# A change to a kernel

A Trainium2 kernel in raw Bass for eight cores. Each change is traced through the code before it is run; then its result is given, and at the end why.

## The inputs

From the reference program:

~~~python
kernel_name = 'mk_prb_d1_jaxref_1024_a08d0b'
def setup_inputs(seed: int = 0):
    np.random.seed(seed)
    _w = jnp.asarray
    def _L0_attn_setup():
        import jax, jax.numpy as jnp
        import numpy as np
        NUM_HEADS = 16
        PAD_ID = 0.0
        key = jax.random.key(seed)
        ks = jax.random.split(key, 9)
        B, T, C = (2, 2048, 1024)
        x = jax.random.normal(ks[0], (B, T, C), dtype=jnp.float32)
        lim = (6.0 / (C + C)) ** 0.5
        def w(k):
            return jax.random.uniform(k, (C, C), dtype=jnp.float32, minval=-lim, maxval=lim)
        def b(k):
            return jax.random.uniform(k, (C,), dtype=jnp.float32)
        return {'x': x, 'wq_w': w(ks[1]), 'wq_b': b(ks[2]), 'wk_w': w(ks[3]), 'wk_b': b(ks[4]), 'wv_w': w(ks[5]), 'wv_b': b(ks[6]), 'wo_w': w(ks[7]), 'wo_b': b(ks[8])}
    _L0_attn_in = _L0_attn_setup()
    def _L0_ffn_setup():
        import jax, jax.numpy as jnp
        import numpy as np
        B, S, D_MODEL, D_HIDDEN = (4, 2048, 1024, 4096)
        def act_quant(x):
            scale = 127.0 / jnp.clip(jnp.max(jnp.abs(x), axis=-1, keepdims=True), 1e-05)
            return jnp.clip(jnp.round(x * scale), -128, 127) / scale
        def weight_quant(w):
            scale = 1.0 / jnp.clip(jnp.mean(jnp.abs(w)), 1e-05)
            return jnp.clip(jnp.round(w * scale), -1, 1) / scale
        def bit_linear(x, w):
            xq = x + jax.lax.stop_gradient(act_quant(x) - x)
            wq = w + jax.lax.stop_gradient(weight_quant(w) - w)
            return jnp.einsum('bsd,hd->bsh', xq, wq)
        def depthwise_conv1d(x_bcl, w, b):
            y = jax.lax.conv_general_dilated(x_bcl, w, window_strides=(1,), padding=[(1, 1)], dimension_numbers=('NCH', 'OIH', 'NCH'), feature_group_count=x_bcl.shape[1])
            return y + b[None, :, None]
        key = jax.random.key(seed)
        ks = jax.random.split(key, 5)
        lim1 = 1.0 / np.sqrt(D_MODEL)
        lim2 = 1.0 / np.sqrt(D_HIDDEN)
        limc = 1.0 / np.sqrt(3.0)
        return {'x': jax.random.normal(ks[0], (B, S, D_MODEL), dtype=jnp.float32), 'w1': jax.random.uniform(ks[1], (D_HIDDEN, D_MODEL), jnp.float32, -lim1, lim1), 'conv_w': jax.random.uniform(ks[2], (D_HIDDEN, 1, 3), jnp.float32, -limc, limc), 'conv_b': jax.random.uniform(ks[3], (D_HIDDEN,), jnp.float32, -limc, limc), 'w2': jax.random.uniform(ks[4], (D_MODEL, D_HIDDEN), jnp.float32, -lim2, lim2)}
    _L0_ffn_in = _L0_ffn_setup()
    _d = {
        "L0_attn_x": _L0_attn_in["x"],
        "L0_attn_wq_w": _L0_attn_in["wq_w"],
        "L0_attn_wq_b": _L0_attn_in["wq_b"],
        "L0_attn_wk_w": _L0_attn_in["wk_w"],
        "L0_attn_wk_b": _L0_attn_in["wk_b"],
        "L0_attn_wv_w": _L0_attn_in["wv_w"],
        "L0_attn_wv_b": _L0_attn_in["wv_b"],
        "L0_attn_wo_w": _L0_attn_in["wo_w"],
        "L0_attn_wo_b": _L0_attn_in["wo_b"],
        "L0_ffn_w1": _L0_ffn_in["w1"],
        "L0_ffn_conv_w": _L0_ffn_in["conv_w"],
        "L0_ffn_conv_b": _L0_ffn_in["conv_b"],
        "L0_ffn_w2": _L0_ffn_in["w2"],
    }
    _x0 = _d["L0_attn_x"]
    _d["L0_attn_x"] = jax.random.normal(jax.random.fold_in(jax.random.key(seed), 1), (8, 2048, 1024), dtype=_x0.dtype)
    del _x0
    return _d
~~~

## The kernel

This version passes the check below. Parts that the changes do not touch are left out, as marked.

~~~python
import numpy as np
import ml_dtypes
from contextlib import ExitStack
import concourse.bass as bass
import concourse.mybir as mybir
from concourse.bass_utils import run_bass_kernel_spmd
from concourse.alu_op_type import AluOpType as OP
F32 = mybir.dt.float32
BF16 = mybir.dt.bfloat16
AF = mybir.ActivationFunctionType
AX = mybir.AxisListType.X
T, C, H, DH, DF = 2048, 1024, 16, 64, 4096
NT = T // 128
NCH = C // 128
NJC = DF // 128
NHP = H // 2
QB = 512
NQB = T // QB
# ... lines 19 to 26 left out
NP = 5
NB1 = 4
def _build():
    nc = bass.Bass("TRN2", target_bir_lowering=False)
    def din(name, shape, dt=F32):
# ... lines 32 to 38 stand in the diff
    bv_d = din("bv", (128, 8)); bob_d = din("bob", (128, C))
    cwe_d = din("cwe", (128, 192)); ones128_d = din("ones128", (128, 128))
    idf_d = din("identf", (128, 128))
    idb_d = din("identb", (128, 128), BF16)
    out_d = nc.dram_tensor("out", [T, C], F32, kind="ExternalOutput").ap()
    w1q_d = nc.dram_tensor("w1q_stage", [NJC, 128, 1024], BF16, kind="Internal").ap()
    w2q_d = nc.dram_tensor("w2q_stage", [DF, C], BF16, kind="Internal").ap()
    res_d = nc.dram_tensor("res_stage", [T, C], F32, kind="Internal").ap()
    st = ExitStack()
    E = st.enter_context
    semn, cnt = {}, {}
    def sem(name):
        if name not in semn:
            semn[name] = E(nc.semaphore(name))
            cnt[name] = 0
        return semn[name]
# ... lines 55 to 57 left out
    def val(name):
        sem(name); return cnt[name]
    identf = E(nc.sbuf_tensor("identf_s", [128, 128], F32))
    identb = E(nc.sbuf_tensor("identb_s", [128, 128], BF16))
    ones128 = E(nc.sbuf_tensor("ones128_s", [128, 128], F32))
# ... lines 63 to 70 left out
    keep = E(nc.sbuf_tensor("keep", [128, 16], F32))
# ... lines 72 to 82 left out
    tiny = E(nc.sbuf_tensor("tiny", [128, 16], F32))
# ... lines 84 to 89 left out
    A = att.enter_context
    xnT = A(nc.sbuf_tensor("xnT", [128, NCH * 2048], BF16))
    xnTv = xnT.ap().rearrange("p (c t) -> p c t", c=NCH)
    wv_sb = A(nc.sbuf_tensor("wv_sb", [128, 2 * 4096], BF16))
    wqk = A(nc.sbuf_tensor("wqk", [128, 4 * 1024], BF16))
# ... lines 95 to 99 left out
    qbuf = A(nc.sbuf_tensor("qbuf", [128, 2 * 1024], BF16))
    kT = A(nc.sbuf_tensor("kroll", [128, 2 * 2048], BF16))
    kTv = kT.ap().rearrange("p (s t) -> p s t", s=2)
    qz = A(nc.sbuf_tensor("qz", [128, 4 * 1024], BF16))
    v_sb = A(nc.sbuf_tensor("v_sb", [128, NT * H * 65], BF16))
    v_v = v_sb.ap().rearrange("p (t h d) -> p t h d", t=NT, h=H)
    probs = A(nc.sbuf_tensor("probs", [128, NP * 1024], BF16))
    cn = A(nc.sbuf_tensor("cn", [128, 2 * 512], BF16))
    cnv = cn.ap().rearrange("p (s q d) -> p s q d", s=2, q=4)
    psV = A(nc.psum_tensor("psV", [128, 1024], F32))
    psQ = A(nc.psum_tensor("psQ", [128, 1024], F32))
    psS = A(nc.psum_tensor("psS", [128, 2048], F32))
# ... lines 112 to 114 left out
    def w_src(ch):
        if ch < W1CH:
            r, h = ch // 4, ch % 4
            return w1_d[r * 128:(r + 1) * 128, h * 1024:(h + 1) * 1024]
        return w2_d[(ch - W1CH) * 128:(ch - W1CH + 1) * 128, :]
    NW = W1CH + W2CH
    NIT = NHP * NQB
    NSTEP = NIT * NT
    jobs = []
# ... lines 124 to 130 stand in the diff
    for n in range(NT):
        strm_items += [("w", ch) for ch in range(5 * n, min(5 * n + 5, NW))]
# ... lines 133 to 141 stand in the diff
    ready_x, ready_m = {}, 0
    acc = 0.0
    for kind, n in strm_items:
        for part in range(parts[kind]):
            pos = acc + weight[kind] * part / parts[kind]
            i = free_steps[int(pos / total_w * len(free_steps))]
            step_strm[i].append((kind, n, part))
            if kind == "x" and part == 3:
                ready_x[n] = i
            if kind == "m" and part == 0:
# ... lines 152 to 194 stand in the diff
    jobs.append(("t", NIT - 1, 0))
    jidx = {j: n for n, j in enumerate(jobs)}
    NJOB = len(jobs)
    J_QKV = max(n for n, j in enumerate(jobs) if j[0] in "kqv") + 1
    J_X = max(n for n, j in enumerate(jobs) if j[0] == "x") + 1
    pv_at = {i: [] for i in range(-1, NSTEP + 1)}
    for g in range(NSTEP):
        late = {0: 2, 1: 1, 2: 1}.get(g % NT, 0)
        pv_at[g + 1 + late].append(g)
# ... lines 204 to 210 stand in the diff
        return strm[:, b * 1024:(b + 1) * 1024]
    def a_sync(q):
        for i in range(NT):
            b = i % 8
            if i >= 8:
# ... lines 216 to 218 left out
        def z_store(ch):
            b = ch % 2
            q.wait_ge(sem("wqv"), ch + 1)
            src = qbuf[:, b * 1024:(b + 1) * 1024]
            if ch < W1CH:
                r, h = ch // 4, ch % 4
# ... lines 225 to 227 left out
            else:
                dst = w2q_d[(ch - W1CH) * 128:(ch - W1CH + 1) * 128, :]
            q.dma_start(out=dst, in_=src).then_inc(sem(f"wqst{b}"), 16)
        for n, (kind, m) in enumerate(loads):
# ... lines 232 to 236 left out
                        in_=src).then_inc(sem(f"sm_l{b}"), 16)
            if n >= 4 and loads[n - 4][0] == "z":
                z_store(loads[n - 4][1])
        for ch in range(NW - 4, NW):
            z_store(ch)
# ... lines 242 to 255 stand in the diff
            g.wait_ge(sem("pq_pe"), jidx[("q", 4 * (hp - 2) + 3, 0)] + 1)
            g.dma_start(out=wqk[:, o + 1024:o + 2048], in_=wk_d[hp]).then_inc(
                sem(f"wk_l{hp % 2}"), 16)
            g.dma_start(out=wqk[:, o:o + 1024], in_=wq_d[hp]).then_inc(
                sem(f"wq_l{hp % 2}"), 16)
    on("gpsimd", a_gload)
    def a_scalar_consts(s):
        s.dma_start(out=identb[:], in_=idb_d[:]).then_inc(sem("cstb"), 16)
# ... lines 264 to 267 left out
        ]:
            s.dma_start(out=dst, in_=src).then_inc(sem("cst"), 16)
    on("scalar", a_scalar_consts)
    CST = 16 * 8
    def a_scalar(s):
# ... lines 273 to 287 left out
        def tile_evac(i):
            for half in range(2):
                n = 2 * i + half
                s.wait_ge(sem("ln_t"), n + 1)
                s.activation(out=xnTv[:, 4 * half:4 * half + 4, i * 128:(i + 1) * 128],
# ... lines 293 to 295 left out
        for i in range(NT):
# ... lines 297 to 299 left out
        tile_evac(NT - 1)
        for i in range(NSTEP):
            s.wait_ge(sem("p_s"), i + 1)
            if i >= NP:
                s.wait_ge(sem("p_pv"), i - NP + 1)
            s.activation(out=probs[:, (i % NP) * 1024:(i % NP + 1) * 1024],
                         in_=psS[:, (i % 2) * 1024:(i % 2 + 1) * 1024],
                         func=AF.Exp, scale=0.125, bias=-B0).then_inc(sem("p_e"), 1)
# ... lines 308 to 314 stand in the diff
            for half in range(2):
                n = 2 * i + half
                if n >= 4:
                    t.wait_ge(sem("ln_e"), n - 3)
                for j in range(4):
                    c = 4 * half + j
                    mm = t.matmul(psS[:, (n % 4) * 512 + j * 128:(n % 4) * 512 + (j + 1) * 128],
                                  qbuf[:, b * 1024 + c * 128:b * 1024 + (c + 1) * 128],
                                  identb[:], start=True, stop=True)
                mm.then_inc(sem("ln_t"), 1)
        def piece(job, p):
            kind, a, b = job
            if p == 0 and jidx[job] >= 2:
                t.wait_ge(sem("pq_ev"), jidx[job] - 1)
            ps = slot(job)
            if kind == "k":
                if p == 0:
                    t.wait_ge(sem(f"wk_l{a % 2}"), 16 * (a // 2 + 1))
                    if a == 0:
                        t.wait_ge(sem("ln_e"), 8 * (b + 1))
                o = (a % 2) * 2048 + 1024 + p * 128
                mm = t.matmul(ps, wqk[:, o:o + 128], xnTv[:, p, b * 512:(b + 1) * 512],
                              start=(p == 0), stop=(p == 7))
            elif kind == "q":
                hp, qb = a // NQB, a % NQB
                if p == 0:
                    t.wait_ge(sem(f"wq_l{hp % 2}"), 16 * (hp // 2 + 1))
                    if hp == 0:
                        t.wait_ge(sem("ln_e"), 8 * (qb + 1))
                o = (hp % 2) * 2048 + p * 128
                mm = t.matmul(ps, wqk[:, o:o + 128], xnTv[:, p, qb * 512:(qb + 1) * 512],
                              start=(p == 0), stop=(p == 7))
            elif kind == "v":
                if p == 0:
# ... lines 349 to 356 stand in the diff
                for j in range(4):
                    mm = t.matmul(ps[:, j * 128:(j + 1) * 128], cnv[:, a % 2, j, :], identb[:],
                                  start=True, stop=True)
            elif kind == "x":
                t.wait_ge(sem("xq_w"), a + 1)
                for j in range(4):
                    o = (a % 2) * 1024 + (4 * b + j) * 128
                    mm = t.matmul(ps[:, j * 128:(j + 1) * 128], qbuf[:, o:o + 128], identb[:],
                                  start=True, stop=True)
            else:
                t.wait_ge(sem("ws_r"), 1)
                mm = t.matmul(ps[:, 0:2], ones128[:], tiny[:, 2:4], start=True, stop=True)
            if p == last_piece[kind]:
                mm.then_inc(sem("pq_pe"), 1)
        def scores(g):
            it, kc = divmod(g, NT)
            hp = it // NQB
            if g == 0:
                t.wait_ge(sem("ln_e"), 2 * NT)
            if g >= 2:
                t.wait_ge(sem("p_e"), g - 1)
            if kc == 0:
                t.wait_ge(sem("pq_ev"), jidx[("q", it, 0)] + 1)
            if it % NQB == 0 and kc % 4 == 0:
                t.wait_ge(sem("pq_ev"), jidx[("k", hp, kc // 4)] + 1)
            for hh in range(2):
                mm = t.matmul(psS[:, (g % 2) * 1024 + hh * 512:(g % 2) * 1024 + (hh + 1) * 512],
                              kTv[:, hp % 2, kc * 128:(kc + 1) * 128],
                              qz[:, (it % 4) * 1024 + hh * 512:(it % 4) * 1024 + (hh + 1) * 512],
                              start=True, stop=True)
            mm.then_inc(sem("p_s"), 1)
        def pv(g):
            it, kc = divmod(g, NT)
# ... lines 390 to 396 stand in the diff
                for qt in range(4):
                    o = (g % NP) * 1024 + hh * 512 + qt * 128
                    mm = t.matmul(psV[:, hh * 512 + qt * 65:hh * 512 + (qt + 1) * 65],
                                  probs[:, o:o + 128], v_v[:, kc, 2 * hp + hh, :],
                                  start=(kc == 0 and qt == 0), stop=(kc == NT - 1),
                                  skip_group_check=True)
            mm.then_inc(sem("p_pv"), 1)
        for i in range(NT):
            tile_transpose(i)
            if i >= 1:
                for job in head_after[i]:
                    for p in range(8):
                        piece(job, p)
        for job in head_after[NT]:
            for p in range(8):
                piece(job, p)
        scores(0)
        for i in range(NSTEP):
            if i + 1 < NSTEP:
                scores(i + 1)
            for job, p in step_pieces[i]:
                piece(job, p)
            for g in pv_at[i]:
# ... lines 420 to 426 stand in the diff
        v.wait_ge(sem("p0v"), 1)
        v.tensor_scalar(tiny[:, 0:1], tiny[:, 4:5], 2.0 ** -30, 1.0,
                        OP.add, OP.subtract).then_inc(sem("p0v"), 1)
        v.wait_ge(sem("p0v"), 2)
        v.tensor_scalar(tiny[:, 1:2], tiny[:, 0:1], 2.0 ** 30, None,
                        OP.mult).then_inc(sem("p0v"), 1)
        v.wait_ge(sem("p0v"), 3)
        v.tensor_scalar(meff[:], tiny[:, 1:2], M64, M32,
                        OP.mult, OP.add).then_inc(sem("p0v"), 1)
        v.wait_ge(sem("p0v"), 4)
        v.tensor_scalar(meffneg[:], meff[:], -1.0, None, OP.mult).then_inc(sem("p0v"), 1)
# ... lines 438 to 442 left out
        def stats(i):
# ... lines 444 to 452 left out
            v.tensor_scalar(keep[:, i:i + 1], xt[:, 0:1], mvar[:, 2 * i:2 * i + 1], 0.0,
                            OP.subtract, OP.not_equal)
        def rsqrt(p):
# ... lines 456 to 464 left out
            dep(v.tensor_tensor(w, r0, r0, OP.mult))
            v.wait_ge(sem("dv"), dv[0])
            dep(v.tensor_tensor(w, w, ve, OP.mult))
            v.wait_ge(sem("dv"), dv[0])
            dep(v.tensor_scalar(w, w, -0.5, 1.5, OP.mult, OP.add))
            v.wait_ge(sem("dv"), dv[0])
            dep(v.tensor_tensor(rstd[:, cols], r0, w, OP.mult))
            v.wait_ge(sem("dv"), dv[0])
            v.tensor_tensor(nmr[:, cols], negm[:, cols], rstd[:, cols],
                            OP.mult).then_inc(sem("ln_s"), 1)
        def evac(job):
            kind, a, b = job
            ps = slot(job)
            v.wait_ge(sem("pq_pe"), jidx[job] + 1)
            if kind == "k":
                if a >= 2:
                    v.wait_ge(sem("p_s"), 64 * (a - 1))
                v.tensor_scalar(kTv[:, a % 2, b * 512:(b + 1) * 512], ps, bkc[:, a:a + 1], None,
                                OP.add).then_inc(sem("pq_ev"), 1)
            elif kind == "q":
                hp, o = a // NQB, (a % 4) * 1024
                if a == 0:
                    v.wait_ge(sem("qz0"), 1)
                if a >= 4:
                    v.wait_ge(sem("p_s"), NT * (a - 3))
                v.tensor_scalar(qz[0:64, o:o + 512], ps[0:64, :], bqc[0:64, hp:hp + 1], None,
                                OP.add)
# ... lines 492 to 502 stand in the diff
                v.tensor_scalar(ctxv[:, hp, qb * 512:(qb + 1) * 512], ps, bvc[:, hp:hp + 1], None,
                                OP.add).then_inc(sem("pq_ev"), 1)
            elif kind == "x":
                v.tensor_copy(xqTv[:, 4 * b:4 * b + 4, a * 128:(a + 1) * 128],
                              ps.rearrange("p (c t) -> p c t", c=4)).then_inc(sem("pq_ev"), 1)
            else:
                v.tensor_scalar(mw[:], ps[:, 0:2], 1.0 / (C * DF), 1e-5,
                                OP.mult, OP.max).then_inc(sem("pq_ev"), 1)
                v.wait_ge(sem("pq_ev"), jidx[job] + 1)
                v.reciprocal(sw[:], mw[:])
                v.tensor_scalar(cws[:], cws[:], mw[:, 0:1], None, OP.mult)
                v.tensor_scalar(cwe[:], cwe[:], mw[:, 0:1], None,
                                OP.mult).then_inc(sem("wmv"), 1)
        def norm(it):
            s2 = it % 2
            v.wait_ge(sem("p_pv"), NT * (it + 1))
            if it >= 2:
                v.wait_ge(sem("pq_pe"), jidx[("t", it - 2, 0)] + 1)
# ... lines 521 to 524 left out
            for hh in range(2):
                acc_v = psV[:, hh * 512:hh * 512 + 260].rearrange("p (q d) -> p q d", q=4)
                v.wait_ge(sem("dv"), dv[0] - 1 + hh)
                v.tensor_tensor(cnv[:, s2, :, hh * 64:(hh + 1) * 64], acc_v[:, :, 0:64],
                                rden[:, 4 * hh:4 * hh + 4].unsqueeze(2).to_broadcast([128, 4, 64]),
                                OP.mult).then_inc(sem("cn_w"), 1)
# ... lines 531 to 533 left out
        def strm_task(kind, n, part):
# ... lines 535 to 538 left out
            elif kind == "x":
                xt = strm_slot((kind, n))
                if part == 0:
                    strm_wait((kind, n))
                    v.tensor_scalar(xt, xt, negm[:, n:n + 1], rstd[:, n:n + 1],
                                    OP.add, OP.mult).then_inc(sem("xq_a"), 1)
# ... lines 545 to 555 left out
                else:
                    v.wait_ge(sem("dv"), dv[0])
                    v.tensor_scalar(xt, xt, tiny[:, 9:10], meff[:, 0:1],
                                    OP.mult, OP.add).then_inc(sem("xq_a"), 1)
                    v.wait_ge(sem("xq_a"), 2 * n + 2)
                    if n < 2:
                        v.wait_ge(sem("ln_t"), 2 * NT)
                    else:
                        v.wait_ge(sem("pq_pe"), jidx[("x", n - 2, 1)] + 1)
                    xqv = v.tensor_scalar(qbuf[:, (n % 2) * 1024:(n % 2 + 1) * 1024], xt,
                                          meffneg[:, 0:1], tiny[:, 7:8], OP.add, OP.mult)
                    xqv.then_inc(sem("xq_w"), 1)
                    v.engine_nop().then_inc(sem("sm_done"), 1)
            elif kind == "m":
                v.wait_ge(sem("sm_done"), lidx[("w", NW - 1)] + 1)
                v.reduce_sum(tiny[:, 2:3], wsum[:, 0:W1CH], axis=AX)
                v.reduce_sum(tiny[:, 3:4], wsum[:, W1CH:NW], axis=AX).then_inc(sem("ws_r"), 1)
            else:
                wt = strm_slot((kind, n))
                if part == 0:
# ... lines 576 to 578 left out
                    v.tensor_scalar(wt, wt, sc, 1.0, OP.mult, OP.min).then_inc(sem("wz"), 1)
# ... lines 580 to 583 left out
                else:
                    v.wait_ge(sem("wz"), 2 * n + 2)
                    if n < 2:
                        v.wait_ge(sem("pq_pe"), J_X)
                    else:
                        v.wait_ge(sem(f"wqst{n % 2}"), 16 * (n // 2))
# ... lines 590 to 600 stand in the diff
        for i in range(NT - 4, NT + 1):
            for job in head_after[i]:
                evac(job)
        for i in range(NSTEP):
            it, s = divmod(i, NT)
            if s == 1 and it >= 1:
                norm(it - 1)
            for kind, n, part in step_strm[i]:
                strm_task(kind, n, part)
            for job in step_jobs[i]:
                evac(job)
        norm(NIT - 1)
        evac(("t", NIT - 1, 0))
    on("vector", a_vector)
    att.close()
    psA = E(nc.psum_tensor("psA", [128, 2048], F32))
    psC = E(nc.psum_tensor("psC", [128, 1536], F32))
    psX = E(nc.psum_tensor("psX", [128, 512], F32))
    NHR = 52
    NHQ = 4
    NB2 = 6
    LAG = 6
    NPAIR = (NTB - 1) * NJC
    NM2 = NPAIR + NJC
# ... lines 625 to 673 left out
    def p5_gload(g):
        g.wait_ge(sem("pq_pe"), J_QKV)
        for cc in range(NCH):
            g.dma_start(out=wo_bf[:, cc * 1024:(cc + 1) * 1024],
                        in_=wo_d[cc * 128:(cc + 1) * 128, :]).then_inc(sem("pj_wo"), 16)
            inc("pj_wo", 16)
    on("gpsimd", p5_gload)
    PJWO = val("pj_wo")
    def p5_gpsimd(g):
        g.wait_ge(sem("pj_bob"), 16)
        for ti in range(NT):
            b = ti % 3
            g.wait_ge(sem(f"pj_xl{b}"), 16 * (ti // 3 + 1))
# ... lines 687 to 689 left out
        for r in range(NM2):
            g.wait_ge(sem("f_chs"), min(r // NJC, NTB - 1) + 1)
            if r >= 2:
                g.wait_ge(sem("f_q"), r - 1)
            g.tensor_tensor(h_unit(r), h_unit(r), shb_unit(r), OP.mult).then_inc(sem("f_qa"), 1)
    on("gpsimd", p5_gpsimd)
    def p5_scalar(s):
        s.wait_ge(sem("wqv"), NW)
        s.wait_ge(sem("wqst0"), WQST)
        s.wait_ge(sem("wqst1"), WQST)
        def center_tap(tb, jc):
            g = tb * NJC + jc
            o = (g % 3) * 512
            ps = mbank(g)
# ... lines 704 to 727 left out
        def abs_one(tb, jc):
            g = tb * NJC + jc
# ... lines 730 to 735 left out
        def scale_rows(tb):
            s.wait_ge(sem("f_chb"), tb + 1)
            if tb >= 1:
                s.wait_ge(sem("f_qa"), tb * NJC)
            s.activation(out=shb_sb[:], in_=psX[:, 0:512],
                         func=AF.Identity).then_inc(sem("f_chs"), 1)
        for tb in range(NTB):
            for jc in range(NJC):
# ... lines 744 to 750 left out
            silu_one(tb, NJC - 2)
            abs_one(tb, NJC - 3)
            silu_one(tb, NJC - 1)
            abs_one(tb, NJC - 2)
            abs_one(tb, NJC - 1)
# ... lines 756 to 763 stand in the diff
                if n >= 4:
                    t.wait_ge(sem("pj_ev"), n - 3)
                for cc in range(NCH):
                    mm = t.matmul(psA[:, (n % 4) * 512:(n % 4) * 512 + 512],
                                  ctxv[:, cc, ti * 128:(ti + 1) * 128],
                                  wo_bf[:, cc * 1024 + co * 512:cc * 1024 + (co + 1) * 512],
                                  start=(cc == 0), stop=(cc == NCH - 1))
                mm.then_inc(sem("pj_o"), 1)
        def mm1(tb, jc):
            g = tb * NJC + jc
            b = g % NB1
            t.wait_ge(sem(f"f_w1l{b}"), 16 * (g // NB1 + 1))
            if g >= 3:
                t.wait_ge(sem("f_cv"), g - 2)
            for cc in range(NCH):
                mm = t.matmul(mbank(g),
                              w1q_sb[:, b * 1024 + cc * 128:b * 1024 + (cc + 1) * 128],
                              xqTv[:, cc, tb * 512:tb * 512 + 512],
                              start=(cc == 0), stop=(cc == NCH - 1))
            if tb == 0:
                if jc >= 1:
                    t.wait_ge(sem("f_e"), jc)
                for cc in range(NCH):
                    halo = xqT[:, cc * 2048 + 511:cc * 2048 + 511 + 1536].rearrange(
                        "p (b w) -> p b w", b=3)[:, :, 0:2]
                    mm = t.matmul(psX[:, jc * 6:jc * 6 + 6],
                                  w1q_sb[:, b * 1024 + cc * 128:b * 1024 + (cc + 1) * 128],
                                  halo, start=(cc == 0), stop=(cc == NCH - 1))
            mm.then_inc(sem("f_m1"), 1)
# ... lines 793 to 798 left out
        def w2_wait(n):
            t.wait_ge(sem(f"f_w2l{n % NB2}"), 16 * (n // NB2 + 1))
        def mm2_pair(r):
# ... lines 802 to 805 left out
            if p in (0, 15):
                for j in range(4):
                    if p == 0 and k >= 1:
                        t.wait_ge(sem("f_fin"), 4 * (k - 1) + j + 1)
                    for m in range(2):
                        mm = mm2_one(k, r, 2 * r + m, j, 2 * p + m, m * 256 + (j // 2) * 128)
                    if p == 15 and j < 3:
                        mm.then_inc(sem("f_bk"), 1)
            else:
                for m in range(2):
                    for j in range(4):
                        mm = mm2_one(k, r, 2 * r + m, j, 2 * p + m, m * 256 + (j // 2) * 128)
            mm.then_inc(sem("f_m2"), 1)
        def chain_max(tb):
# ... lines 820 to 822 left out
            for j in range(4):
                mm = t.transpose(psX[:, j * 128:(j + 1) * 128],
                                 amw[:, j * 128:(j + 1) * 128], identf[:])
            mm.then_inc(sem("f_cht"), 1)
        def chain_rows(tb):
            t.wait_ge(sem("f_chd"), 4 * (tb + 1))
            for j in range(4):
# ... lines 830 to 839 stand in the diff
                r = (tb - 1) * NJC + jc - LAG
                if r == 0:
                    t.wait_ge(sem("pj_ev"), 2 * NT)
                if r >= 0:
                    mm2_pair(r)
# ... lines 845 to 855 left out
        t.wait_ge(sem("f_cv"), NTB * NJC)
        k6, k7 = 2 * NTB - 2, 2 * NTB - 1
        for jc in range(NJC - 4):
# ... lines 859 to 866 left out
            for j in range(4):
                mm = mm2_one(k7, r, n, j, jc, 256 + (j // 2) * 128)
            mm.then_inc(sem("f_m2"), 1)
        for jc in range(NJC - 4, NJC):
            t.wait_ge(sem("f_q"), NPAIR + jc + 1)
            w2_wait(2 * NPAIR + jc)
        for k, col in ((k6, 0), (k7, 256)):
            for j in range(4):
                for jc in range(NJC - 4, NJC):
                    mm = mm2_one(k, NPAIR + jc, 2 * NPAIR + jc, j, jc, col + (j // 2) * 128)
                mm.then_inc(sem("f_bk"), 1)
    on("tensor", p5_tensor)
    def p5_vector(v):
        v.wait_ge(sem("wmv"), 1)
        def evac(ti):
            b = ti % 3
            for co in range(2):
                n = ti * 2 + co
                v.wait_ge(sem("pj_o"), n + 1)
                v.wait_ge(sem("pj_xb"), ti + 1)
                dst = xb[:, b * 1024 + co * 512:b * 1024 + (co + 1) * 512]
                v.tensor_tensor(dst, psA[:, (n % 4) * 512:(n % 4) * 512 + 512], dst,
                                OP.add).then_inc(sem("pj_ev"), 1)
        def conv(tb, jc):
            g = tb * NJC + jc
            ub = g % 3
            ps = mbank(g)
            ua = u_sb[:, ub * 512:(ub + 1) * 512]
            if tb == 0:
                v.wait_ge(sem("f_m1"), g + 1)
                v.tensor_tensor(edge[:, jc * 6:jc * 6 + 6], psX[:, jc * 6:jc * 6 + 6],
                                cwe[:, jc * 6:jc * 6 + 6], OP.mult).then_inc(sem("f_e"), 1)
            v.wait_ge(sem("f_c1"), g + 1)
            v.scalar_tensor_tensor(ua[:, 1:512], ps[:, 0:511], cws[:, jc * 3:jc * 3 + 1],
                                   ua[:, 1:512], OP.mult, OP.add).then_inc(sem("f_o2"), 1)
# ... lines 902 to 928 left out
        def chain(tb):
# ... lines 930 to 936 left out
            v.tensor_scalar(shc[:, tb * 4:tb * 4 + 4], mx4[:], 1.0 / 127.0, mw[:, 1:2],
                            OP.mult, OP.mult).then_inc(sem("f_v"), 1)
            v.wait_ge(sem("f_v"), 4 * tb + 4)
            for j in range(4):
                v.tensor_scalar(dg[:, j * 128:(j + 1) * 128], identf[:], rc4[:, j:j + 1],
                                127.0, OP.mult, OP.mult).then_inc(sem("f_chd"), 1)
# ... lines 943 to 948 left out
        def finals(k):
            tb, half = k // 2, k % 2
            for j in range(4):
# ... lines 952 to 957 left out
                b = (k % 2) * 2 + j // 2
                if j % 2 == 0:
                    v.wait_ge(sem(f"f_xl{b}"), 16 * (k // 2 + 1))
                ti = tb * 4 + half * 2 + j // 2
                osl = xo[:, b * 1024 + (j % 2) * 512:b * 1024 + (j % 2) * 512 + 512]
# ... lines 963 to 973 stand in the diff
        for tb in range(1, NTB):
            for jc in range(NJC):
                if jc == 21:
                    finals(2 * tb - 2)
                if jc == 5 and tb >= 2:
                    finals(2 * tb - 3)
                r = (tb - 1) * NJC + jc - LAG + 1
# ... lines 981 to 995 left out
        for jc in range(NJC):
# ... lines 997 to 1000 left out
    def p5_sync(q):
        def x_load(ti):
            b = ti % 3
            if ti >= 3:
                q.wait_ge(sem(f"pj_st{b}"), 16 * (ti // 3))
            q.dma_start(out=xb[:, b * 1024:(b + 1) * 1024],
                        in_=x_d[ti * 128:(ti + 1) * 128, :]).then_inc(sem(f"pj_xl{b}"), 16)
        def res_store(ti):
            b = ti % 3
            q.wait_ge(sem("pj_ev"), 2 * ti + 2)
            q.dma_start(out=res_d[ti * 128:(ti + 1) * 128, :],
                        in_=xb[:, b * 1024:(b + 1) * 1024]).then_inc(sem(f"pj_st{b}"), 16)
            inc(f"pj_st{b}", 16)
        def w1_load(g):
            b = g % NB1
            if g >= NB1:
                q.wait_ge(sem("f_m1"), g - NB1 + 1)
            q.dma_start(out=w1q_sb[:, b * 1024:(b + 1) * 1024],
                        in_=w1q_d[g % NJC]).then_inc(sem(f"f_w1l{b}"), 16)
        def w2_load(n):
            jc = w2_unit(n)
            if n >= NB2:
                q.wait_ge(sem("f_m2"), w2_step(n - NB2) + 1)
            q.dma_start(out=w2q_sb[:, (n % NB2) * 1024:(n % NB2 + 1) * 1024],
                        in_=w2q_d[jc * 128:(jc + 1) * 128, :]).then_inc(
                            sem(f"f_w2l{n % NB2}"), 16)
        def xr_load(k):
            for m in range(2):
                b = (k % 2) * 2 + m
                if k >= 2:
                    q.wait_ge(sem(f"f_st{b}"), 16 * (k // 2))
                ti = 2 * k + m
                q.dma_start(out=xo[:, b * 1024:(b + 1) * 1024],
                            in_=res_d[ti * 128:(ti + 1) * 128, :]).then_inc(sem(f"f_xl{b}"), 16)
        def out_store(k):
            for m in range(2):
                b = (k % 2) * 2 + m
                ti = 2 * k + m
                q.wait_ge(sem("f_fin"), 4 * k + 2 * m + 2)
                q.dma_start(out=out_d[ti * 128:(ti + 1) * 128, :],
                            in_=xo[:, b * 1024:(b + 1) * 1024]).then_inc(sem(f"f_st{b}"), 16)
                inc(f"f_st{b}", 16)
        q.wait_ge(sem("pq_pe"), J_QKV)
        q.dma_start(out=bob, in_=bob_d[:]).then_inc(sem("pj_bob"), 16)
        for ti in range(3):
            x_load(ti)
        q.wait_ge(sem("wqv"), NW)
        q.wait_ge(sem("wqst0"), WQST)
# ... lines 1049 to 1070 stand in the diff
                w2_load(2 * r + NB2 + 1)
                k = r // 16
                if k >= 1 and r % 16 == 3:
                    out_store(k - 1)
                if k >= 1 and r % 16 == 10 and k + 1 < 2 * NTB - 2:
                    xr_load(k + 1)
        for n in range(2 * (NPAIR - LAG) + NB2, NW2):
            w2_load(n)
            if n == 2 * NPAIR + 8:
                out_store(2 * NTB - 3)
                xr_load(2 * NTB - 2)
                xr_load(2 * NTB - 1)
        out_store(2 * NTB - 2)
        out_store(2 * NTB - 1)
        for b in range(4):
            q.wait_ge(sem(f"f_st{b}"), val(f"f_st{b}"))
# ... lines 1087 to 1090 left out
def kernel(L0_attn_x, L0_attn_wq_w, L0_attn_wq_b, L0_attn_wk_w, L0_attn_wk_b,
           L0_attn_wv_w, L0_attn_wv_b, L0_attn_wo_w, L0_attn_wo_b,
           L0_ffn_w1, L0_ffn_conv_w, L0_ffn_conv_b, L0_ffn_w2):
    f32 = lambda a: np.ascontiguousarray(np.asarray(a, dtype=np.float32))
    x = f32(L0_attn_x)
    def colswizzle(w, nb, bw):
        wt = np.asarray(w, dtype=np.float32).T
        return np.ascontiguousarray(
# ... lines 1099 to 1105 stand in the diff
    cw = f32(np.asarray(L0_ffn_conv_w).reshape(32, 128, 3).transpose(1, 0, 2).reshape(128, 96))
    cb = f32(np.asarray(L0_ffn_conv_b).reshape(32, 128).T)
    bq = f32(np.asarray(L0_attn_wq_b).reshape(8, 128).T)
    bk = f32(np.asarray(L0_attn_wk_b).reshape(8, 128).T)
    bv = f32(np.asarray(L0_attn_wv_b).reshape(8, 128).T)
    bob = f32(np.broadcast_to(np.asarray(L0_attn_wo_b).reshape(1, C), (128, C)))
# ... lines 1112 to 1114 left out
    identb = np.eye(128, dtype=ml_dtypes.bfloat16)
    if _NC_CACHE[0] is None:
        _NC_CACHE[0] = _build()
    nc = _NC_CACHE[0]
    shared = dict(wq_t=wq_t, wk_t=wk_t, wv_t=wv_t, wo_t=wo_t, w1_t=w1_t,
                  w2_t=w2_t, cw=cw, cb=cb, bq=bq, bk=bk, bv=bv, bob=bob, cwe=cwe, ones128=ones128,
                  identf=identf, identb=identb)
# ... lines 1122 to 1126 left out
~~~

## The check

Each version is built for the chip and then run in the instruction-level simulator with its race detector on. The run must end, and the outputs must be finite and agree with the reference within bounds. A version can fail by a data race, a semaphore race, a deadlock, NaN or inf, wrong values, a read of memory that it has not written, or a refusal by the build. The simulator fills memory that was never written with NaN and refuses most reads of bytes that still belong to an earlier tile.

## Change 1, to the kernel above

~~~diff
--- before.py
+++ after.py
@@ -32,7 +32,7 @@
         return nc.dram_tensor(name, list(shape), dt, kind="ExternalInput").ap()
     x_d = din("x", (T, C))
     wq_d = din("wq_t", (8, 128, 1024)); wk_d = din("wk_t", (8, 128, 1024))
-    wv_d = din("wv_t", (2, 128, 4096)); wo_d = din("wo_t", (C, C))
+    wv_d = din("wv_t", (4, 128, 2048)); wo_d = din("wo_t", (C, C))
     w1_d = din("w1_t", (C, DF)); w2_d = din("w2_t", (DF, C))
     cw_d = din("cw", (128, 96)); cb_d = din("cb", (128, 32))
     bq_d = din("bq", (128, 8)); bk_d = din("bk", (128, 8))
@@ -124,7 +124,9 @@
     head_after = {i: [] for i in range(NT + 1)}
     for i in range(1, NT + 1):
         if i % 4 == 0:
-            head_after[i] += [("k", 0, i // 4 - 1), ("q", i // 4 - 1, 0)]
+            head_after[i].append(("k", 0, i // 4 - 1))
+        if i in (4, 8):
+            head_after[i].append(("q", i // 4 - 1, 0))
         head_after[i].append(("v", i - 1, 0))
         jobs += head_after[i]
     strm_items = []
@@ -133,9 +135,9 @@
         if 5 * n < NW <= 5 * n + 5:
             strm_items.append(("m", 0))
         strm_items.append(("x", n))
-    strm_items += [("z", ch) for ch in range(NW)]
-    weight = {"w": 2.5, "x": 4.6, "m": 1.0, "z": 3.7}
-    parts = {"w": 1, "x": 4, "m": 1, "z": 3}
+    strm_items += [("gap", 0)] + [("z", ch) for ch in range(NW)]
+    weight = {"w": 2.5, "x": 4.6, "m": 1.0, "gap": 8.0, "z": 3.7}
+    parts = {"w": 1, "x": 4, "m": 1, "gap": 0, "z": 3}
     total_w = sum(weight[k] for k, _ in strm_items)
     free_steps = [i for i in range(3, NSTEP - 24) if i % NT not in (0, 1)]
     step_strm = {i: [] for i in range(NSTEP)}
@@ -152,43 +154,58 @@
                 ready_m = i
         acc += weight[kind]
     step_pieces = {i: [] for i in range(NSTEP)}
-    cap = [1.0, 2.4, 2.4, 0.3, 0.3] + [1.3] * 11
-    pend_x = sorted((i, n) for n, i in ready_x.items())
-    m_done = False
+    n_pieces = {"k": 8, "q": 8, "v": 8, "t": 1, "x": 1, "m": 1}
+    piece_cost = {"k": 1.0, "q": 1.0, "v": 0.55, "t": 0.3, "x": 0.3, "m": 0.5}
+    evac_steps = {"k": 2, "q": 3, "v": 2, "t": 2, "x": 2, "m": 2}
+    cap_full = [1.2, 2.4, 2.4, 0.6, 0.6] + [1.8] * 11
+    cap_less = [1.0, 2.0, 2.0, 0.4, 0.4] + [1.2] * 11
+    due = {}
     for it in range(NIT):
-        hp = it // NQB
-        big = []
+        hp, s0 = it // NQB, it * NT
+        big = [("v", (2 * it + m) % NT, 1 + (2 * it + m) // NT) for m in range(2)
+               if 2 * it + m < 3 * NT]
         if hp < NHP - 1:
-            big.append(("k", hp + 1, it % NQB))
-        if 2 <= it < NIT - 2:
+            big.insert(0, ("k", hp + 1, it % NQB))
+        if it < NIT - 2:
             big.append(("q", it + 2, 0))
-        if it < NT:
-            big.append(("v", it, 1))
-        n_p = 8 * len(big)
-        done, s, t_due = 0, 0, it >= 1
-        cum = 0.0
-        for s in range(NT):
-            step = it * NT + s
-            cum += cap[s]
-            target = int(round(n_p * cum / sum(cap)))
-            while True:
-                if done % 8 == 0:
-                    if t_due and s >= 6:
-                        step_pieces[step].append((("t", it - 1, 0), 0))
-                        t_due = False
-                    if not m_done and ready_m < step - 1 and s >= 2:
-                        step_pieces[step].append((("m", 0, 0), 0))
-                        m_done = True
-                    while pend_x and pend_x[0][0] < step - 1 and s >= 2:
-                        n = pend_x.pop(0)[1]
-                        step_pieces[step] += [(("x", n, 0), 0), (("x", n, 1), 0)]
-                if done >= target:
+        for m, job in enumerate(big):
+            due[job] = s0 + (0, 4, 8, 10)[m]
+        if it >= 1:
+            due[("t", it - 1, 0)] = s0 + 5
+    for n, step in ready_x.items():
+        due[("x", n, 0)] = due[("x", n, 1)] = step + 2
+    due[("m", 0, 0)] = ready_m + 2
+    wait_list = sorted(due, key=lambda jb: due[jb])
+    ends = [-9, -9]
+    kinds = ["v", "v"]
+    cur, nxt = None, 0
+    credit = 0.0
+    for step in range(NSTEP):
+        cap = cap_full if step < 25 * NT else cap_less
+        credit = min(credit + cap[step % NT], 4.0)
+        while credit > 0.3:
+            if cur is None:
+                ready = [jb for jb in wait_list if due[jb] <= step]
+                if not ready or step < ends[-2] + evac_steps[kinds[-2]]:
                     break
-                step_pieces[step].append((big[done // 8], done % 8))
-                done += 1
-        assert done == n_p and not t_due
-    assert m_done and not pend_x
-    last_piece = {"k": 7, "q": 7, "v": 7, "t": 0, "x": 0, "m": 0}
+                small = [jb for jb in ready if jb[0] in "txm"]
+                cur, nxt = (small or ready)[0], 0
+                wait_list.remove(cur)
+            step_pieces[step].append((cur, nxt))
+            credit -= piece_cost[cur[0]]
+            nxt += 1
+            if nxt == n_pieces[cur[0]]:
+                ends.append(step)
+                kinds.append(cur[0])
+                cur = None
+    assert cur is None and not wait_list, (cur, wait_list)
+    first_z = min(i for i in range(NSTEP) for e in step_strm[i] if e[0] == "z")
+    done_at = {jb: step for step in range(NSTEP) for jb, p in step_pieces[step]}
+    assert done_at[("m", 0, 0)] < first_z and done_at[("x", NT - 1, 1)] < first_z
+    assert all(done_at[("q", it, 0)] < it * NT - 2 for it in range(2, NIT))
+    assert all(done_at[("k", hp, b)] < hp * 64 + 4 * b - 2 for hp in range(1, NHP) for b in range(4))
+    assert all(done_at[("v", ti, q)] < q * 128 + ti - 1 for q in range(1, 4) for ti in range(NT))
+    last_piece = {k: n - 1 for k, n in n_pieces.items()}
     step_jobs = {i: [j for j, p in step_pieces[i] if p == last_piece[j[0]]] for i in range(NSTEP)}
     for i in range(NSTEP):
         jobs += step_jobs[i]
@@ -204,7 +221,7 @@
     def slot(j):
         n = jidx[j] % 2
         return psQ[:, n * 512:(n + 1) * 512]
-    loads = [e for e in strm_items if e[0] != "m"]
+    loads = [e for e in strm_items if e[0] in "wxz"]
     lidx = {e: n for n, e in enumerate(loads)}
     def strm_slot(e):
         b = lidx[e] % 4
@@ -242,14 +259,16 @@
     on("sync", a_sync)
     WQST = 16 * (NW // 2)
     def a_gload(g):
-        g.memset(qz[:], 0.0).then_inc(sem("qz0"), 1)
+        g.dma_start(out=wv_sb[:, 0:2048], in_=wv_d[0]).then_inc(sem("wv_l0"), 16)
         g.dma_start(out=wqk[:, 1024:2048], in_=wk_d[0]).then_inc(sem("wk_l0"), 16)
         g.dma_start(out=wqk[:, 0:1024], in_=wq_d[0]).then_inc(sem("wq_l0"), 16)
-        g.dma_start(out=wv_sb[:, 0:4096], in_=wv_d[0]).then_inc(sem("wv_l0"), 16)
+        g.memset(qz[:], 0.0).then_inc(sem("qz0"), 1)
         g.wait_ge(sem("ln_x"), NT - 2)
         g.dma_start(out=wqk[:, 3072:4096], in_=wk_d[1]).then_inc(sem("wk_l1"), 16)
         g.dma_start(out=wqk[:, 2048:3072], in_=wq_d[1]).then_inc(sem("wq_l1"), 16)
-        g.dma_start(out=wv_sb[:, 4096:8192], in_=wv_d[1]).then_inc(sem("wv_l1"), 16)
+        for n in range(1, 4):
+            g.dma_start(out=wv_sb[:, n * 2048:(n + 1) * 2048], in_=wv_d[n]).then_inc(
+                sem(f"wv_l{n}"), 16)
         for hp in range(2, NHP):
             o = (hp % 2) * 2048
             g.wait_ge(sem("pq_pe"), jidx[("k", hp - 2, 3)] + 1)
@@ -308,7 +327,6 @@
     on("scalar", a_scalar)
     def a_tensor(t):
         t.wait_ge(sem("cstb"), 16)
-        t.wait_ge(sem("cst"), CST)
         def tile_transpose(i):
             t.wait_ge(sem("ln_x"), i + 1)
             b = i % 2
@@ -349,8 +367,8 @@
                     t.wait_ge(sem(f"wv_l{b}"), 16)
                     if b == 0:
                         t.wait_ge(sem("ln_e"), 2 * (a + 1))
-                mm = t.matmul(ps, xnTv[:, p, a * 128:(a + 1) * 128],
-                              wv_sb[:, b * 4096 + p * 512:b * 4096 + (p + 1) * 512],
+                mm = t.matmul(ps[:, 0:256], xnTv[:, p, a * 128:(a + 1) * 128],
+                              wv_sb[:, b * 2048 + p * 256:b * 2048 + (p + 1) * 256],
                               start=(p == 0), stop=(p == 7))
             elif kind == "t":
                 t.wait_ge(sem("cn_w"), 2 * (a + 1))
@@ -390,7 +408,7 @@
             hp = it // NQB
             t.wait_ge(sem("p_e"), g + 1)
             if it % NQB == 0:
-                t.wait_ge(sem("pq_ev"), jidx[("v", kc, hp // 4)] + 1)
+                t.wait_ge(sem("pq_ev"), jidx[("v", kc, hp // 2)] + 1)
             for hh in range(2):
                 if kc == 0 and it >= 1:
                     t.wait_ge(sem("cn_w"), 2 * (it - 1) + hh + 1)
@@ -420,7 +438,6 @@
                 pv(g)
         for g in pv_at[NSTEP]:
             pv(g)
-        piece(("t", NIT - 1, 0), 0)
     on("tensor", a_tensor)
     def a_vector(v):
         v.memset(tiny[:, 4:5], 1.0).then_inc(sem("p0v"), 1)
@@ -492,11 +509,11 @@
                 v.tensor_scalar(qz[64:128, o + 512:o + 1024], ps[64:128, :],
                                 bqc[64:128, hp:hp + 1], None, OP.add).then_inc(sem("pq_ev"), 1)
             elif kind == "v":
-                v.tensor_scalar(v_v[:, a, 8 * b:8 * b + 8, 0:64],
-                                ps.rearrange("p (h d) -> p h d", h=8), keep[:, a:a + 1], None,
-                                OP.mult)
-                v.tensor_copy(v_v[:, a, 8 * b:8 * b + 8, 64:65],
-                              keep[:, a:a + 1].unsqueeze(1).to_broadcast([128, 8, 1])
+                v.tensor_scalar(v_v[:, a, 4 * b:4 * b + 4, 0:64],
+                                ps[:, 0:256].rearrange("p (h d) -> p h d", h=4),
+                                keep[:, a:a + 1], None, OP.mult)
+                v.tensor_copy(v_v[:, a, 4 * b:4 * b + 4, 64:65],
+                              keep[:, a:a + 1].unsqueeze(1).to_broadcast([128, 4, 1])
                               ).then_inc(sem("pq_ev"), 1)
             elif kind == "t":
                 hp, qb = a // NQB, a % NQB
@@ -590,11 +607,12 @@
                     v.tensor_scalar(qbuf[:, (n % 2) * 1024:(n % 2 + 1) * 1024], wt,
                                     meffneg[:, 0:1], None, OP.add).then_inc(sem("wqv"), 1)
                     v.engine_nop().then_inc(sem("sm_done"), 1)
-        v.wait_ge(sem("cst"), CST)
         for i in range(NT):
             stats(i)
             if i % 4 == 3:
                 rsqrt(i // 4)
+            if i == 5:
+                v.wait_ge(sem("cst"), CST)
             if i >= 5:
                 for job in head_after[i - 4]:
                     evac(job)
@@ -756,8 +774,6 @@
         scale_rows(NTB - 1)
     on("scalar", p5_scalar)
     def p5_tensor(t):
-        t.wait_ge(sem("pq_ev"), NJOB)
-        t.wait_ge(sem("pj_wo"), PJWO)
         def proj(ti):
             for co in range(2):
                 n = ti * 2 + co
@@ -830,10 +846,23 @@
                 mm = t.matmul(psX[:, j * 128:(j + 1) * 128], ones128[:],
                               dg[:, j * 128:(j + 1) * 128], start=True, stop=True)
             mm.then_inc(sem("f_chb"), 1)
+        t.wait_ge(sem("p_e"), NSTEP)
+        mm1(0, 0)
+        j_t = ("t", NIT - 1, 0)
+        t.wait_ge(sem("pq_ev"), jidx[j_t] - 1)
+        t.wait_ge(sem("cn_w"), 2 * NIT)
+        for j in range(4):
+            mm = t.matmul(slot(j_t)[:, j * 128:(j + 1) * 128], cnv[:, (NIT - 1) % 2, j, :],
+                          identb[:], start=True, stop=True)
+        mm.then_inc(sem("pq_pe"), 1)
+        mm1(0, 1)
+        t.wait_ge(sem("pq_ev"), NJOB)
+        t.wait_ge(sem("pj_wo"), PJWO)
         for ti in range(NT):
             proj(ti)
-            mm1(0, 2 * ti)
-            mm1(0, 2 * ti + 1)
+            for jc in (2 * ti + 2, 2 * ti + 3):
+                if jc < NJC:
+                    mm1(0, jc)
         for tb in range(1, NTB):
             for jc in range(NJC):
                 mm1(tb, jc)
@@ -963,11 +992,11 @@
                 v.scalar_tensor_tensor(osl, gbank(k, j), shc[:, ti:ti + 1], osl,
                                        OP.mult, OP.add).then_inc(sem("f_fin"), 1)
         for ti in range(NT):
-            evac(ti)
             for jc in (2 * ti, 2 * ti + 1):
                 conv(0, jc)
                 if jc >= 5 and jc % 2 == 1:
                     amax(0, (jc - 5) // 2)
+            evac(ti)
         amax(0, 14)
         amax(0, 15)
         amax_fold(0)
@@ -1049,22 +1078,27 @@
         q.wait_ge(sem("wqst1"), WQST)
         for g in range(NB1):
             w1_load(g)
+        w1_load(NB1)
+        w1_load(NB1 + 1)
         for ti in range(NT):
             res_store(ti)
-            for g in (2 * ti + NB1, 2 * ti + 1 + NB1):
-                w1_load(g)
+            for g in (2 * ti + NB1 + 2, 2 * ti + 3 + NB1):
+                if g < NJC + NB1:
+                    w1_load(g)
             if ti >= 1 and ti + 2 < NT:
                 x_load(ti + 2)
         q.wait_ge(sem("pj_o"), 2 * NT)
-        for n in range(NB2):
-            w2_load(n)
-        for b in range(3):
-            q.wait_ge(sem(f"pj_st{b}"), val(f"pj_st{b}"))
-        xr_load(0)
-        xr_load(1)
         for i in range(NJC, NTB * NJC):
             if i + NB1 < NTB * NJC:
                 w1_load(i + NB1)
+            if NJC <= i < NJC + 3:
+                w2_load(2 * (i - NJC))
+                w2_load(2 * (i - NJC) + 1)
+            if i == NJC + 4:
+                for b in range(3):
+                    q.wait_ge(sem(f"pj_st{b}"), val(f"pj_st{b}"))
+                xr_load(0)
+                xr_load(1)
             r = i - NJC - LAG
             if r >= 0:
                 w2_load(2 * r + NB2)
@@ -1099,7 +1133,7 @@
             wt.reshape(8, 128, nb, bw).transpose(2, 1, 0, 3).reshape(nb, 128, 8 * bw))
     wq_t = colswizzle(L0_attn_wq_w, 8, 128)
     wk_t = colswizzle(L0_attn_wk_w, 8, 128)
-    wv_t = colswizzle(L0_attn_wv_w, 2, 512)
+    wv_t = colswizzle(L0_attn_wv_w, 4, 256)
     wo_t = f32(np.asarray(L0_attn_wo_w).T)
     w1_t = f32(np.asarray(L0_ffn_w1).T)
     w2_t = f32(np.asarray(L0_ffn_w2).T)
~~~

### Trace

1. Hunks in order.
   - `wv_d` becomes (4,128,2048).
   - Head q jobs shrink to i = 4, 8.
   - A `("gap", 0)` item is added, with 0 parts and weight 8.
   - A new piece scheduler with asserts replaces the old one.
   - `loads` keeps only kinds in "wxz".
   - `a_gload` is reordered, with semaphores `wv_l0..3`.
   - PE loses its `cst` wait, and the vector `cst` wait moves to i == 5.
   - v jobs use `ps[:, 0:256]` and four heads each.
   - The last t job moves into `p5_tensor`, between `mm1(0, 0)` and `mm1(0, 1)`.
   - `p5_vector` runs conv before evac.
   - `p5_sync` loads w1, w2 and xr in a new order.
   - The host `colswizzle` for wv takes 4, 256.

2. v layout. `colswizzle(..., 4, 256)` gives (4, 128, 8*256), which matches `wv_d`. The operand is `wv_sb[:, b*2048+p*256 : ...]`; at b=3, p=7 it ends at 8192, the tensor's width. The output is 256 columns and evacuation splits it `h=4` into heads 4b..4b+3. `pv` reads heads 2hp and 2hp+1 and waits on `("v", kc, hp // 2)`: hp=7 gives b=3, heads 14 and 15. The jobs `2*it+m < 48` yield b=1..3 for all 16 tiles, and the head supplies b=0. Coverage is complete.

3. Can the gap item break the stream? `range(0)` emits no task, only `acc` moves. `loads` omits it and `lidx` stays contiguous, so the `sm_done` counts match.

4. Constants. Which PE read relied on `cst`? The transposes in `a_tensor` use `identb`, covered by `cstb`; `chain_max` reads `identf`, later on PE than the m job below. `ones128` is read in the m job after `ws_r`, which vector increments long after its own `cst` wait. Vector's first evac is at i=5, `head_after[1]`, directly after the moved wait, so `bkc`, `bqc` and `bvc` are covered. `stats` lines 444 to 452 and part of `rsqrt` are left out; the printed parts touch `keep`, `xt`, `mvar`, `r0` and the like, not DMA constants.

5. gpsimd head. wv, wk and wq of index 0 are issued before the memset. `evac` of q 0 still waits `qz0`. v jobs wait `wv_l{b}` at 16, one DMA per semaphore, so no count is shared.

6. Scheduler order. One `cur` runs to its end, so job order equals `pq_pe` order. A job waits `pq_ev >= jidx-1`, meaning two jobs back is evacuated. The gate `step < ends[-2] + evac_steps` keeps that evac in an earlier vector step. kT slot a%2: the evac of k(a) waits `p_s 64*(a-1)`, and the job is due no earlier than step 64(a-1), so the score is already issued. q(a) waits NT*(a-3) while it runs at iteration a-2 or later. Neither can stall.

7. Can vector's x part 3 wait on `("x", n-2, 1)` that PE reaches too late? Assuming W1CH + W2CH = 64 (32 each, as the stage tensors suggest; the lines are left out), total weight is 479.4 over 425 free steps. x12..x15 then become ready at about steps 223, 229, 233, 237; m at 219; the first z at 248.
   - Running the credits by hand from step 208: q of iteration 13 ends near 225 and m runs at 225. x12's two jobs run at 228, after the gate 225+3.
   - t runs at 230 and k runs 230..233. x13 falls at 233 and 235. x14 falls at 235 and 237. x15 falls at 239 and 240.
   - Vector at 233 needs x12 (228), and at 237 needs x13 (235). Both are behind it. 240 < 248 satisfies the `first_z` assert.

8. Other asserts. An iteration costs 8+8+8.8+0.3 = 25.1 against 27.0 for `cap_full`. After iteration 24 no v remains, giving 16.3 against 19.0. Delayed q(16), due 234, finishes near 247, below 254. v rows for q=1 finish by iteration 7, below step 128. No assert is seen to fire, though the whole table is not formed here.

9. `mm1(0, 0)` ahead of the last t job: PSUM. psV, psQ, psS took 2, 2 and 4 banks; if the released banks are reused in order, psA covers psV and psQ, and psC and psX cover psS. `mbank` is left out; its use with g%3 and three psC banks fits psC. psS was last read by exp, closed by `t.wait_ge(sem("p_e"), NSTEP)`. The t job writes psQ, still outside psC and psX, after `jidx[j_t] - 1`. `proj` touches psA only after `pq_ev` NJOB, which follows the vector's norm reads of psV.

10. Does `mm1(0, 0)` read `xqTv` before every x evacuation? PE has by then passed pieces that waited `pq_ev` far beyond the last x job. `w1_load(0)` also waits `wqv` NW. Closed twice.

11. Freed SBUF. Activation's center tap may now write `u_sb` after f_m1 = 1, while `cn` is still to be read by the t matmuls. kT, qz, v_sb and probs are safe: their PE reads precede `mm1(0, 0)`, and the Trainium skill says MATMULs complete in program order. For `cn` the deciding offsets are in lines 625 to 673, left out. The vector's conv comes after `evac(t)`, so only the center tap is exposed. This stays open.

12. Deadlock at the boundary. `mm1(0, 0)` needs a w1 load, which needs z stores, none of which needs t. Vector then evacuates t; conv(0,0) increments `f_e`, and `mm1(0, 1)` waits `f_e` 1. Sync's `w1_load(4)` and `(5)` wait f_m1 1 and 2, both before `proj(0)`. At trip ti: `proj(ti)` waits `pj_ev` up to 2ti-2, evac(ti-2); `mm1(0, 2ti+3)` waits `f_e` 2ti+3, conv(2ti+2), after evac(ti), which needs only `proj(ti)` and `pj_xb`. Last: ti=14 runs jc 30, 31; ti=15 runs proj alone. There is no cycle.

13. Sync loads. ti=14 loads g=34, 35, the latter waiting f_m1 32, and ti=15 is skipped by `g < NJC + NB1`. The next loop starts with 36, so none is lost. w2 loads 0..5 go at i=32..34, before `w2_load(6)` at i=38; PE's `mm2_pair(0)` is at jc=6. `xr_load(0)` at i=36 waits all `pj_st`, ahead of `finals(0)` at jc=21.

14. Forecast: orders removed are re-established by `p_e`, `cn_w`, `pq_ev` and the FIFO engines. The riskiest new access is `mm1(0, 0)` writing the old psS banks, closed by the `p_e` NSTEP wait. What remains is the unseen placement of `u_sb` against `cn`, which would be a data race. A pass is the likelier result.

Verdict before the run: it passes the check (chance of passing: 80 in 100).

### Result

The version passed the check. It also gave the right result on a Trainium2 chip.

## Why change 1 passed

A near version deadlocked:

~~~text
DeadlockException: Deadlock detected!
simulate(): machine quiescent with 5 timeline(s) still parked — deadlock:
  Core 0: PE waits for DVE, DVE waits for PE.
  Core 0: PE is stuck at I-14105 (EventSemaphore, just before kernel.py:805): f_e (Sem164) is 0 and must be >= 1. DVE I-17385 (TensorTensor, kernel.py:926) would add 1, but comes 5 instructions after I-12377, where DVE is stuck; 31 more instructions would add to it.
  Core 0: DVE is stuck at I-12377 (EventSemaphore, just before kernel.py:520): pq_pe (Sem126) is 192 and must be >= 193. PE I-14119 (Matmult, kernel.py:856) would add 1, but comes 14 instructions after I-14105, where PE is stuck.
[cut]
~~~

From that version to this one:

~~~diff
--- before.py
+++ after.py
@@ -849,5 +849,4 @@
         t.wait_ge(sem("p_e"), NSTEP)
         mm1(0, 0)
-        mm1(0, 1)
         j_t = ("t", NIT - 1, 0)
         t.wait_ge(sem("pq_ev"), jidx[j_t] - 1)
@@ -857,4 +856,5 @@
                           identb[:], start=True, stop=True)
         mm.then_inc(sem("pq_pe"), 1)
+        mm1(0, 1)
         t.wait_ge(sem("pq_ev"), NJOB)
         t.wait_ge(sem("pj_wo"), PJWO)
~~~

The version holds because `mm1(0, 1)` stands after the last t job's matmuls. The break shown above was a cycle between PE and DVE. In `mm1`, `if jc >= 1:` leads to `t.wait_ge(sem("f_e"), jc)`, so `mm1(0, 0)` needs no `f_e` but `mm1(0, 1)` needs 1. Only `conv(0, 0)` gives that first increment. It sits in `p5_vector`, behind `evac(("t", NIT - 1, 0))`, which waits for `pq_pe` at `jidx[job] + 1`.

The jobs are 32 k, 32 q, 64 v, 32 t, 32 x and 1 m: 193, so the last t has index 192 and its evacuation needs `pq_pe` 193. In this version `mm.then_inc(sem("pq_pe"), 1)` precedes `mm1(0, 1)`.

The near version put `mm1(0, 1)` before it. Its message shows both halves: PE stuck on `f_e` 0 against 1, DVE stuck on `pq_pe` 192 against 193. The distance from I-14105 to I-14119 is 14: eight halo matmuls, two waits and four t matmuls, the last of which increments. The rule, from the code and the message: each engine runs its own stream in order, so an increment placed behind its own engine's wait cannot help that wait.

The trace in hindsight. The forecast was right. Step 12 decided it: "Vector then evacuates t; conv(0,0) increments `f_e`, and `mm1(0, 1)` waits `f_e` 1" is the order that the near version broke. Step 14 named `mm1(0, 0)` writing the old psS banks as the riskiest new access, closed by the `p_e` wait, while the run points to this order. The recounts agree: 479.4 weight, 425 free steps, z from step 248, loads up to 35.

Step 7 rests on the chunk counts and a credit state at step 208 that was not formed in full; the passing build settles the asserts, not those step numbers. Step 9 rests on `mbank` and bank reuse, step 11 on the placement of `u_sb` and `cn`. The simulator pass, with its race detector on, reports no race there; the chip gave the right result, which proves no ordering.

To carry over. When a matmul of the next phase is moved ahead of the last job of the previous one, check for each wait inside it whether the engine that must answer is still held, in its own order, by that last job.
